# A change to a kernel

A Trainium2 kernel in raw Bass. Each change is traced through the code before it is run; then its result is given, and at the end why.

## The inputs

From the reference program:

~~~python
kernel_name = 'mk_gnn_resnorm_d2_gnn_r8_a61ec8'
~~~

The reference program's inputs, by name, type and shape:

~~~text
x: float32 [384, 1024]
src: int32 [6528]
dst: int32 [6528]
edge_type_5: int32 [6528]
L0_gnn_edge_type_weights: float32 [4]
L0_gnn_wq: float32 [1024, 1024]
L0_gnn_bq: float32 [1024]
L0_gnn_wk: float32 [1024, 1024]
L0_gnn_bk: float32 [1024]
L0_gnn_wv: float32 [1024, 1024]
L0_gnn_bv: float32 [1024]
L0_gnn_wiq: float32 [1024, 1024]
L0_gnn_biq: float32 [1024]
L0_gnn_wik: float32 [1024, 1024]
L0_gnn_bik: float32 [1024]
L0_gnn_wiv: float32 [1024, 1024]
L0_gnn_biv: float32 [1024]
L0_gnn_wo: float32 [1024, 1024]
L0_gnn_bo: float32 [1024]
L1_gnn_rms_w: float32 [1024]
L1_gnn_W_down: float32 [1024, 256]
L1_gnn_Wl: float32 [256, 256]
L1_gnn_Wr: float32 [256, 256]
L1_gnn_att: float32 [4, 64]
L1_gnn_W_up: float32 [256, 1024]
~~~

## The kernel

This version passes the check below. Parts that the changes do not touch are left out, as marked.

~~~python
from contextlib import ExitStack
import numpy as np
import concourse.bass as bass
from concourse import mybir
F32 = mybir.dt.float32
F32R = mybir.dt.float32r
I32 = mybir.dt.int32
U32 = mybir.dt.uint32
BF16 = mybir.dt.bfloat16
ALU = mybir.AluOpType
ACT = mybir.ActivationFunctionType
AX = mybir.AxisListType
P = 128
N = 384
NT = N // P
F = 1024
FT = F // P
H0, D0 = 16, 64
SCALE0 = 1.0 / 8.0
H1, D1 = 4, 64
HID = H1 * D1
HG = HID + H1
E = 6528
ET = E // P
GT = 3
EG = ET // GT
MASK_TILES = 30
MASK_LAG = 10
NN = N * N
FAR = -2.0e37
PIECES = [(0, slice(0, N * H1 // 2)), (0, slice(N * H1 // 2, N * H1)), (1, slice(0, N * H1)), (2, slice(0, N * H1))]
SLOPE = 0.2
EPS_LN = 1e-5
EPS_RMS = 1e-6
EPS_DEN = 1e-16
V0, V2_, K0, K2_, Q0, Q2_, O0, DOWN, LR, UP, CHUNKS = 0, 8, 16, 24, 32, 40, 48, 56, 58, 59, 61
XP = 4
RAW = 3
RING = 4
AHEAD = 3
HALF = [slice(0, F // 2), slice(F // 2, F)]
FT_ORDER = [6, 7, 0, 1, 2, 3, 4, 5]
BQ, BK, BV, BIQ, BIK, RMSW = range(6)
def evac_number(g):
    if g < V2_:
        return g
    if g < O0:
        return g - 8
    return 40 + g - DOWN
def gnn(nc, w_stream, xT, x, cols, biv, bo, etw, att, edges, srcL, dstL, out):
    ctx = ExitStack()
    with ctx:
        def sb(name, shape, dt):
            return ctx.enter_context(nc.sbuf_tensor(name, shape, dt))
        def sem(name):
            return ctx.enter_context(nc.semaphore(name))
        psum = ctx.enter_context(nc.psum_tensor("psum", [P, 8, 512], F32))
        bank = [psum[:, i, :] for i in range(8)]
        tab_mask = [nc.dram_tensor(f"tab_mask{i}", [NN + P, 1], F32, kind="Internal").ap() for i in range(2)]
        tab_count = nc.dram_tensor("tab_count", [NN + P, 1], F32, kind="Internal").ap()
        tab_score = [nc.dram_tensor(f"tab_score{i}", [NN + P, H1], F32, kind="Internal").ap() for i in range(2)]
# ... lines 62 to 100 left out
        K = 1024
        ARENA = 138 * K
        base = nc.sbuf_base
        ctx.enter_context(nc.sbuf_tensor("arena", [P, ARENA // 4], F32))
        def at(name, offset, shape, dt):
            return nc.alloc_sbuf_tensor_at(name, shape, dt, offset=base + offset)
# ... lines 107 to 113 left out
        k2_lo = at("k2_lo", 60 * K, [P, FT, N], F32R)
        v2_hi = at("v2_hi", 72 * K, [P, NT, F], F32R)
        v2_lo = at("v2_lo", 84 * K, [P, NT, F], F32R)
        q2_hi = at("q2_hi", 96 * K, [P, 2, N], F32R)
# ... lines 118 to 173 left out
        v2_done = sem("v2_done")
        v2_sum = sem("v2_sum")
        v2_hi_ready = sem("v2_hi_ready")
        v2_lo_ready = sem("v2_lo_ready")
        consts = sem("consts")
# ... lines 179 to 221 left out
        g_hi_ready = sem("g_hi_ready")
        lr_hi_ready = sem("lr_hi_ready")
        lr_lo_ready = sem("lr_lo_ready")
        rows_loaded = sem("rows_loaded")
        square_ready = sem("square_ready")
        onehot_ready = sem("onehot_ready")
        onehot_last_ready = sem("onehot_last_ready")
        msg_done = sem("msg_done")
        z_ready = sem("z_ready")
        z_used = sem("z_used")
        score_part = sem("score_part")
        score_ready = sem("score_ready")
        score_put = [sem(f"score_put{i}") for i in range(2)]
        scores_loaded = [sem(f"scores_loaded{i}") for i in range(len(PIECES))]
        max1_ready = sem("max1_ready")
        exp1_done = sem("exp1_done")
        sum1_ready = sem("sum1_ready")
        p1_ready = sem("p1_ready")
        t1_done = sem("t1_done")
        at_hi_ready = sem("at_hi_ready")
        at_lo_ready = sem("at_lo_ready")
        av1_done = sem("av1_done")
        o2_hi_ready = sem("o2_hi_ready")
        o2_lo_ready = sem("o2_lo_ready")
        up_done = sem("up_done")
        norm_ready = sem("norm_ready")
        x2_ready = sem("x2_ready")
        x2_last = sem("x2_last")
        stored = sem("stored")
        block = ctx.enter_context(nc.Block())
        def tile_ahead(h):
            return h // 2 + 1 if h % 2 == 0 and h < H0 - 2 else None
        def chunk_ahead(h):
            return Q2_ + AHEAD + (1 if h == 0 else (h + 3) // 2) if h == 0 or h % 2 == 1 and h < H0 - 2 else None
        def rows(h):
            return slice(64 * (h % 2), 64 * (h % 2) + 64)
        def xT_raw_sum(i):
            return xT_raw[:].rearrange("p k n -> p (k n)")[:, 512 * i:512 * i + 512]
        def w_slot(w, wo, down, g):
            if DOWN <= g < LR:
                return down[:, g - DOWN, :]
            if O0 + RING <= g < DOWN - 1:
                return wo[:, g - O0 - RING, :]
            return w[:, (O0 if g == DOWN - 1 else g) % RING, :]
        def wait_free(eng, g):
            if DOWN <= g < LR:
                eng.wait_ge(av_done, H0)
            elif g == UP + 1:
                wait_used(eng, O0 + RING)
            elif O0 + RING <= g < DOWN - 1:
                wait_used(eng, Q2_ + FT - 1)
            elif g == DOWN - 1:
                wait_used(eng, O0)
            elif g >= RING:
                wait_used(eng, g - RING)
        def wait_used(eng, g):
            if V2_ <= g < K0:
                eng.wait_ge(v2_done, g - V2_ + 1 if g < K0 - 1 else FT + NT - 1)
            elif O0 <= g < O0 + RING:
                eng.wait_ge(out0_part, g - O0 + 1)
            elif O0 + RING <= g < DOWN:
                eng.wait_ge(out0_done, 2 * NT)
            else:
                eng.wait_ge(proj_done, evac_number(g) + 1)
        @block.sync
        def _(eng):
            def load_chunk(g):
                if g >= RAW:
                    eng.wait_ge(w_hi_ready, g - RAW + 1)
                    eng.wait_ge(w_lo_ready, g - RAW + 1)
                eng.dma_start(w_raw[:, g % RAW, :], w_stream[g]).then_inc(w_loaded[g % RAW], 16)
            for c in range(XP):
                s = slice(2 * c, 2 * c + 2)
                eng.dma_start(xT_raw[:, s, :], xT[:, s, :]).then_inc(x_loaded[c], 16)
                if c == 0:
                    eng.dma_start(w_raw[:, 0, HALF[0]], w_stream[0][:, HALF[0]]).then_inc(half_loaded, 16)
                    eng.dma_start(w_raw[:, 0, HALF[1]], w_stream[0][:, HALF[1]]).then_inc(w_loaded[0], 16)
                    eng.dma_start(ints[:], edges).then_inc(small_loaded, 16)
                    eng.dma_start(w4[:], etw.partition_broadcast(P)).then_inc(small_loaded, 16)
                    eng.dma_start(colv[:], cols).then_inc(small_loaded, 16)
            load_chunk(1)
            for g in range(2, CHUNKS):
                if g == V2_ + 1:
                    eng.dma_start(bias_row[:], biv.partition_broadcast(P)).then_inc(biv_loaded, 16)
                if g == V2_ + 2:
                    eng.wait_ge(consts, 3)
                    eng.dma_start(tab_count[0:NN, :].rearrange("(r p m) o -> p r (m o)", p=P, m=N), diag[:]) \
                       .then_inc(count_filled, 16)
                    eng.dma_start(tab_count[NN:NN + P, :], diag[:, 0, 0:1]).then_inc(count_filled, 16)
                if V2_ + 4 <= g < V2_ + 6:
                    eng.wait_ge(far_ready, 1)
                    eng.dma_start(tab_score[g - V2_ - 4][0:NN, :].rearrange("(p m) h -> p (m h)", p=P), far[:]) \
                       .then_inc(score_filled, 16)
                if g == V2_ + 6:
                    eng.dma_start(xn[:], x.rearrange("(r p) f -> p r f", p=P)).then_inc(xn_loaded, 16)
                if g == K0 + 7:
                    eng.wait_ge(v2_sum, 6)
                    eng.dma_start(bias_row[:], bo.partition_broadcast(P)).then_inc(bo_loaded, 16)
                load_chunk(g)
                if g == DOWN + 1:
                    eng.wait_ge(av_done, H0)
                    eng.dma_start(src_row[:], srcL.partition_broadcast(P)).then_inc(rows_loaded, 16)
                    eng.dma_start(dst_row[:], dstL.partition_broadcast(P)).then_inc(rows_loaded, 16)
                    eng.wait_ge(xb_ready, 1)
                    eng.dma_start(att_row[:], att.partition_broadcast(P)).then_inc(att_loaded, 16)
            for i in range(2):
                eng.wait_ge(score_put[i], 16 * ((ET + NT + 1 - i) // 2))
            eng.wait_ge(msg_done, GT * (EG + 1))
            for r, half in PIECES:
                for sc, tab in zip((sc0, sc1), tab_score):
                    rows_r = tab[r * P * N:(r + 1) * P * N, :].rearrange("(p s) h -> p (s h)", p=P)
                    eng.dma_start(sc[:, r, half], rows_r[:, half]).then_inc(scores_loaded[PIECES.index((r, half))], 16)
            for r in range(NT - 1):
                eng.wait_ge(x2_ready, r + 1)
                eng.dma_start(out[r * P:(r + 1) * P, :], xn[:, r, :]).then_inc(stored, 16)
            for c in range(2):
                s = slice(512 * c, 512 * c + 512)
                eng.wait_ge(x2_last, c + 1)
                eng.dma_start(out[N - P:N, s], xn[:, NT - 1, s]).then_inc(stored, 16)
            eng.wait_ge(stored, 16 * (NT + 1))
        @block.gpsimd
        def _(eng):
            eng.memset(ident[:], 0.0).then_inc(pool_step, 1)
            eng.memset(later_mask[:], 0.0).then_inc(pool_step, 1)
            eng.memset(diag[:], 0.0).then_inc(pool_step, 1)
            eng.iota(node_id[:], pattern=[[P, NT]], base=0, channel_multiplier=1,
                     allow_small_or_imprecise_dtypes=True)
            eng.iota(neg_last_id[:], pattern=[[0, 1]], base=-P * (NT - 1), channel_multiplier=-1,
                     allow_small_or_imprecise_dtypes=True)
            eng.iota(dump_row[:], pattern=[[0, 1]], base=NN, channel_multiplier=1,
                     allow_small_or_imprecise_dtypes=True)
            for r in range(NT):
                eng.iota(self_idx[:, r:r + 1], pattern=[[0, 1]], base=r * P * (N + 1), channel_multiplier=N + 1)
            eng.wait_ge(pool_step, 3)
            eng.affine_select(out=ident[:], in_=ident[:], compare_op=ALU.not_equal, fill=1.0,
                              base=0, pattern=[[-1, P]], channel_multiplier=1).then_inc(consts, 1)
            eng.affine_select(out=later_mask[:], in_=later_mask[:], compare_op=ALU.is_ge, fill=1.0,
                              base=0, pattern=[[-1, P]], channel_multiplier=1).then_inc(consts, 1)
            eng.affine_select(out=diag[:], in_=diag[:], compare_op=ALU.not_equal, fill=1.0,
                              base=0, pattern=[[P, NT], [-1, N]], channel_multiplier=1).then_inc(consts, 1)
            eng.memset(far[:, 0:NN // P], FAR).then_inc(pool_step, 1)
            eng.wait_ge(pool_step, 4)
            eng.wait_ge(consts, 3)
            eng.dma_start(tab_mask[1][0:NN, :].rearrange("(p m) o -> p (m o)", p=P), far[:, 0:NN // P]) \
               .then_inc(tab_filled, 16)
            eng.memset(far[:, NN // P:], FAR).then_inc(far_ready, 1)
            eng.wait_ge(wsp_ready, 1)
            eng.affine_select(out=init_mask[:], in_=sp[:, 2, 3:4].unsqueeze(2).to_broadcast([P, NT, N]),
                              compare_op=ALU.is_equal, fill=FAR, base=0, pattern=[[P, NT], [-1, N]],
                              channel_multiplier=1).then_inc(init_ready, 1)
            eng.wait_ge(init_ready, 1)
            eng.dma_start(tab_mask[0][0:NN, :].rearrange("(r p m) o -> p r (m o)", p=P, m=N), init_mask[:]) \
               .then_inc(tab_filled, 16)
            eng.wait_ge(tab_filled, 32)
            for step in range(MASK_LAG + ET - MASK_TILES):
                for i, t in enumerate((step, MASK_TILES + step - MASK_LAG)):
                    first, end = (0, MASK_TILES) if i == 0 else (MASK_TILES, ET)
                    if not first <= t < end:
                        continue
                    eng.wait_ge(idx_ready, t // GT + 1)
                    if t > first:
                        eng.wait_ge(mask_put[i], 16 * (t - first))
                    eng.indirect_dma_start(tab_mask[i], bass.IndirectOffsetOnAxis(ap=idx0[:, t:t + 1].bitcast(U32), axis=0),
                                           wedge[:, t:t + 1], None).then_inc(mask_put[i], 16)
            eng.wait_ge(mask_put[0], 16 * MASK_TILES)
            eng.wait_ge(mask_put[1], 16 * (ET - MASK_TILES))
            eng.wait_ge(v2_lo_ready, 6)
            for i, dst in enumerate((mask, mask_more)):
                eng.dma_start(dst[:], tab_mask[i][0:NN, :].rearrange("(r p m) o -> p r (m o)", p=P, m=N)) \
                   .then_inc(mask_loaded, 16)
            eng.wait_ge(xn_loaded, 16)
            eng.wait_ge(bo_loaded, 16)
            for r in range(NT):
                ins = eng.tensor_tensor(xn[:, r, :], xn[:, r, :], bias_row[:], ALU.add)
            ins.then_inc(xb_ready, 1)
            eng.wait_ge(count_filled, 32)
            eng.wait_ge(same_ready, EG)
            for t in range(ET):
                if t >= 1:
                    eng.wait_ge(count_put, 16 * t)
                eng.indirect_dma_start(tab_count, bass.IndirectOffsetOnAxis(ap=idx1[:, t:t + 1].bitcast(U32), axis=0),
                                       same[:, t:t + 1], None, compute_op=ALU.add).then_inc(count_put, 16)
            eng.wait_ge(count_put, 16 * ET)
            eng.dma_start(count[:], tab_count[0:NN, :].rearrange("(r p m) o -> p r (m o)", p=P, m=N)) \
               .then_inc(count_loaded, 16)
            eng.wait_ge(score_filled, 32)
            for t in range(NT + ET):
                if t % GT == 0:
                    eng.wait_ge(score_ready, t // GT + 1)
                if t >= 2:
                    eng.wait_ge(score_put[t % 2], 16 * (t // 2))
                ix = self_idx[:, t:t + 1] if t < NT else idx1[:, t - NT:t - NT + 1]
                eng.indirect_dma_start(tab_score[t % 2], bass.IndirectOffsetOnAxis(ap=ix.bitcast(U32), axis=0),
                                       score_e[:, t, :], None).then_inc(score_put[t % 2], 16)
        @block.scalar
        def _(eng):
            def split(g):
                if g >= CHUNKS:
                    return
                eng.wait_ge(w_loaded[g % RAW], 16 * (g // RAW + 1))
                wait_free(eng, g)
                eng.activation(w_slot(w_hi, wo_hi, down_hi, g), w_raw[:, g % RAW, :], ACT.Copy).then_inc(w_hi_ready, 1)
            def evac(g, dst, bias):
                n = evac_number(g)
                eng.wait_ge(proj_done, n + 1)
                eng.activation(dst, bank[n % 2][:, 0:N], ACT.Identity, bias=bias).then_inc(evac_hi, 1)
            def count_same(j):
                eng.wait_ge(eq_ready, j + 1)
                if j >= 2:
                    eng.wait_ge(same_ready, j - 1)
                for i in range(GT):
                    t = GT * j + i
                    ins = eng.activation(eq_copy[:, j % 2, i, :], eq[:, j % 2, i, :], ACT.Copy, accum_out=same[:, t:t + 1])
                ins.then_inc(same_ready, 1)
            for c in range(XP):
                s = slice(2 * c, 2 * c + 2)
                eng.wait_ge(x_loaded[c], 16)
                eng.activation(xT_hi[:, s, :], xT_raw[:, s, :], ACT.Copy).then_inc(xhi_ready, 1)
                if c < 2:
                    eng.wait_ge((half_loaded, w_loaded[0])[c], 16)
                    eng.activation(w_hi[:, 0, HALF[c]], w_raw[:, 0, HALF[c]], ACT.Copy) \
                       .then_inc((half_hi_ready, w_hi_ready)[c], 1)
            for g in range(1, AHEAD):
                split(g)
            eng.wait_ge(softplus_in, 1)
            eng.activation(sp[:, 1, :], sp[:, 0, :], ACT.Exp, scale=-1.0).then_inc(act_step, 1)
            eng.wait_ge(act_step, 1)
            eng.activation(sp[:, 2, :], sp[:, 1, :], ACT.Ln, bias=1.0).then_inc(softplus_log, 1)
            eng.wait_ge(small_loaded, 48)
            for g in range(V0, V2_):
                split(g + AHEAD)
                evac(g, a_hi[:, g - V0, :], colv[:, BV, g - V0:g - V0 + 1])
                if g >= V0 + 2:
                    count_same(g - V0 - 2)
            for g in range(V2_, K0):
                split(g + AHEAD)
                count_same(g - V0 - 2)
            for i, g in enumerate(range(K0, K2_)):
                split(g + AHEAD)
                if i < 6:
                    eng.wait_ge(v2_sum, i + 1)
                    r, c = divmod(i, 2)
                    eng.activation(v2_hi[:, r, 512 * c:512 * c + 512], xT_raw_sum(i), ACT.Copy).then_inc(v2_hi_ready, 1)
                evac(g, a_hi[:, g - K0, :], colv[:, BK, g - K0:g - K0 + 1])
                if g - V0 - 2 < EG:
                    count_same(g - V0 - 2)
            eng.wait_ge(tab_filled, 32)
            eng.wait_ge(score_filled, 32)
            for g in range(K2_, Q0):
                split(g + AHEAD)
                evac(g, k2_hi[:, g - K2_, :], colv[:, BIK, g - K2_:g - K2_ + 1])
            for g in range(Q0, Q2_):
                split(g + AHEAD)
                evac(g, a_hi[:, g - Q0, :], colv[:, BQ, g - Q0:g - Q0 + 1])
            split(Q2_ + AHEAD)
            evac(Q2_, q2_hi[:, 0, :], colv[:, BIQ, 0:1])
            def out_hi(k):
                eng.wait_ge(av_done, k + 1)
                eng.activation(oT_hi[rows(k), k // 2, :], bank[7][rows(k), 0:N], ACT.Copy).then_inc(oT_hi_ready, 1)
            def prob_hi(k, i):
                c = NT * k + i
                eng.wait_ge(t_done, c + 1)
                eng.activation(pt_hi[:, k % 2, i, :], bank[5 + c % 2][:, 0:N], ACT.Copy).then_inc(pt_hi_ready, 1)
            def exponential(h, r):
                eng.wait_ge(s_ready, NT * h + r + 1)
                eng.activation(s_buf[:, h % 2, r, :], s_buf[:, h % 2, r, :], ACT.Exp, scale=-1.0,
                               bias=neg_max[:, h, r:r + 1], accum_out=row_sum[:, h, r:r + 1]).then_inc(exp_done, 1)
            for h in range(H0 + 1):
                if h >= 2:
                    out_hi(h - 2)
                if h >= 1:
                    prob_hi(h - 1, 0)
                    prob_hi(h - 1, 1)
                if h < H0:
                    exponential(h, 0)
                if h >= 1:
                    prob_hi(h - 1, 2)
                if h < H0:
                    exponential(h, 1)
                    exponential(h, 2)
                if (t := tile_ahead(h)) is not None:
                    evac(Q2_ + t, q2_hi[:, t % 2, :], colv[:, BIQ, t:t + 1])
                if (g := chunk_ahead(h)) is not None:
                    split(g)
                if h == H0 - 1:
                    split(O0 + RING)
            split(O0 + RING + 1)
            out_hi(H0 - 1)
            for g in range(O0 + RING + 2, LR):
                split(g)
            for r in range(NT):
                eng.wait_ge(var_ready, r + 1)
                eng.activation(st1[:, r, 2:4], st1[:, r, 0:2], ACT.Sqrt).then_inc(std_ready, 1)
            for n, ft in enumerate(FT_ORDER):
                eng.wait_ge(bt_done, n + 1)
                eng.activation(b_hi[:, ft, :], bank[ft][:, 0:N], ACT.Copy, scale=colv[:, RMSW, ft:ft + 1]).then_inc(b_hi_ready, 1)
            eng.wait_ge(rows_loaded, 32)
            def onehots_last(g, u, first=False):
                if not first:
                    eng.wait_ge(onehot_last_ready, g)
                for s, row in enumerate((src_row, dst_row)):
                    eng.activation(square[:, s, :], row[:, bass.ds(GT * P * g, GT * P)], ACT.Square,
                                   bias=neg_last_id[:, 0:1]).then_inc(square_ready, 1)
                for s in range(2):
                    eng.wait_ge(square_ready, 2 * g + s + 1)
                    ins = eng.activation(onehot[:, u, NT * s + NT - 1, :], square[:, s, :], ACT.Relu, scale=-1.0, bias=1.0)
                ins.then_inc(onehot_last_ready, 1)
            split(LR)
            onehots_last(0, 0, first=True)
            for f in range(2):
                eng.wait_ge(proj_done, evac_number(DOWN + f) + 1)
                eng.activation(h_hi[:, f, :], bank[6 + f][:, 0:N], ACT.Copy).then_inc(evac_hi, 1)
            for r in range(NT):
                eng.wait_ge(lr_done, r + 1)
                eng.activation(lr_hi[:, r, :, 0:HID], bank[2 + r].rearrange("p (s f) -> p s f", s=2), ACT.Copy) \
                   .then_inc(lr_hi_ready, 1)
            for r in range(NT):
                eng.wait_ge(g_ready, r + 1)
                eng.activation(lr_hi[:, r, :, HID:HG], g_att[:, r, :].rearrange("p (s h) -> p s h", s=2), ACT.Copy) \
                   .then_inc(g_hi_ready, 1)
                if r == 0:
                    onehots_last(1, 1)
            def positive_part(g, u, buffered):
                for i in range(GT):
                    eng.wait_ge(msg_done, GT * g + i + 1)
                    if buffered:
                        eng.wait_ge(z_used, g - 1)
                    eng.activation(z_buf[:, u, i, :], bank[GT * u + i][:, 0:HID], ACT.Relu, scale=1.0 - SLOPE) \
                       .then_inc(z_ready, 1)
            positive_part(0, 0, False)
            positive_part(1, 1, False)
            onehots_last(2, 0)
            with eng.Fori(2, EG - 2, 2) as g0:
                for u in range(2):
                    positive_part(g0 + u, u, True)
                    onehots_last(g0 + u + 1, 1 - u)
            positive_part(EG - 1, 0, True)
            positive_part(EG, 1, True)
            split(UP)
            split(UP + 1)
            def exponential1(r):
                eng.wait_ge(max1_ready, r + 1)
                for h in range(H1):
                    eng.activation(p1[:, r, h, :], sc0[:, r, :].rearrange("p (s h) -> p h s", h=H1)[:, h, :], ACT.Exp,
                                   bias=m1[:, r, 1, h:h + 1]).then_inc(exp1_done, 1)
            def normalise1(r):
                for h in range(H1):
                    eng.wait_ge(sum1_ready, 2 * r + h // 2 + 1)
                    eng.activation(p1[:, r, h, :], p1[:, r, h, :], ACT.Copy, scale=m1[:, r, 3, h:h + 1]).then_inc(p1_ready, 1)
            exponential1(0)
            normalise1(0)
# ... lines 573 to 576 left out
            for h in range(H1 + 2):
                if h < H1:
                    for i in range(NT):
                        c = NT * h + i
                        eng.wait_ge(t1_done, c + 1)
                        eng.activation(at_hi[:, h, i, :], bank[c % 6][:, 0:N], ACT.Copy).then_inc(at_hi_ready, 1)
                if h >= 2:
                    k = h - 2
                    eng.wait_ge(av1_done, k + 1)
                    eng.activation(o2_hi[rows(k), k // 2, :], bank[6 + k % 2][rows(k), 0:N], ACT.Copy).then_inc(o2_hi_ready, 1)
            def norm2(r):
                eng.wait_ge(norm_ready, r + 1)
                eng.activation(xn[:, r, :], xn[:, r, :], ACT.Identity, scale=st1[:, r, 4:5], bias=st1[:, r, 5:6]) \
                   .then_inc(x2_ready, 1)
# ... lines 591 to 596 left out
        def _(eng):
            steps = [0]
            def link(ins):
                steps[0] += 1
                ins.then_inc(dve_step, 1)
                eng.wait_ge(dve_step, steps[0])
            def split(g):
                if g >= CHUNKS:
                    return
                eng.wait_ge(w_hi_ready, g + 1)
                eng.tensor_tensor(w_slot(w_lo, wo_lo, down_lo, g), w_raw[:, g % RAW, :], w_slot(w_hi, wo_hi, down_hi, g).bitcast(F32),
                                  ALU.subtract).then_inc(w_lo_ready, 1)
            def evac(g, dst, hi, bias):
                n = evac_number(g)
                eng.wait_ge(evac_hi, n + 1)
                eng.scalar_tensor_tensor(out=dst, in0=bank[n % 2][:, 0:N], scalar=bias, in1=hi.bitcast(F32),
                                         op0=ALU.add, op1=ALU.subtract).then_inc(evac_lo, 1)
            def dedupe(j):
                if j >= EG:
                    return
                s = slice(GT * j, GT * j + GT)
                b = bank[6 + j % 2][:, 0:GT * P].rearrange("p (t e) -> p t e", t=GT)
                eng.wait_ge(keyrow_ready, j + 1)
                if j >= 2:
                    eng.wait_ge(same_ready, j - 1)
                eng.tensor_tensor(eq[:, j % 2, :, :], b, key0[:, s].unsqueeze(2).to_broadcast([P, GT, P]),
                                  ALU.is_equal).then_inc(eq_ready, 1)
                eng.wait_ge(eq_ready, j + 1)
                link(eng.tensor_tensor(eql[:], eq[:, j % 2, :, :], later_mask[:].unsqueeze(1).to_broadcast([P, GT, P]),
                                       ALU.mult))
                link(eng.tensor_reduce(later[:, s], eql[:], AX.X, ALU.add))
                link(eng.tensor_scalar(keep[:, s], later[:, s], 0.0, None, ALU.is_equal))
                eng.tensor_tensor(gap[:, 0, s], gap[:, 0, s], keep[:, s], ALU.mult)
                link(eng.tensor_tensor(gap[:, 1, s], gap[:, 1, s], keep[:, s], ALU.mult))
                eng.tensor_scalar(idx0[:, s], gap[:, 0, s], dump_row[:, 0:1], None, ALU.add)
                eng.tensor_scalar(idx1[:, s], gap[:, 1, s], dump_row[:, 0:1], None, ALU.add).then_inc(idx_ready, 1)
            for c in range(XP):
                s = slice(2 * c, 2 * c + 2)
                eng.wait_ge(xhi_ready, c + 1)
                eng.tensor_tensor(xT_lo[:, s, :], xT_raw[:, s, :], xT_hi[:, s, :].bitcast(F32),
                                  ALU.subtract).then_inc(xlo_ready, 1)
                if c < 2:
                    eng.wait_ge((half_hi_ready, w_hi_ready)[c], 1)
                    eng.tensor_tensor(w_lo[:, 0, HALF[c]], w_raw[:, 0, HALF[c]], w_hi[:, 0, HALF[c]].bitcast(F32),
                                      ALU.subtract).then_inc((half_lo_ready, w_lo_ready)[c], 1)
            eng.wait_ge(small_loaded, 48)
            eng.tensor_copy(srcf[:], ints[:, 0, :])
            eng.tensor_copy(dstf[:], ints[:, 1, :])
            link(eng.tensor_copy(typf[:], ints[:, 2, :]))
            eng.scalar_tensor_tensor(out=key0[:], in0=srcf[:], scalar=float(N), in1=dstf[:], op0=ALU.mult,
                                     op1=ALU.add).then_inc(keys_ready, 1)
            link(eng.scalar_tensor_tensor(out=key1[:], in0=dstf[:], scalar=float(N), in1=srcf[:], op0=ALU.mult,
                                          op1=ALU.add))
            eng.scalar_tensor_tensor(out=sp[:, 0, :], in0=w4[:], scalar=-1.0, in1=w4[:], op0=ALU.mult,
                                     op1=ALU.max).then_inc(softplus_in, 1)
            for g in range(1, AHEAD):
                split(g)
            eng.wait_ge(consts, 3)
            eng.tensor_copy(ident_r[:], ident[:]).then_inc(ident_ready, 1)
            eng.wait_ge(softplus_log, 1)
            link(eng.scalar_tensor_tensor(out=sp[:, 3, :], in0=w4[:], scalar=0.0, in1=sp[:, 2, :], op0=ALU.max,
                                          op1=ALU.add))
            eng.tensor_scalar(sp[:, 2, :], sp[:, 3, :], 1.0 / SCALE0, None, ALU.mult).then_inc(wsp_ready, 1)
            eng.wait_ge(wsp_ready, 1)
            def edge_values():
                eng.tensor_scalar(gap[:, 0, :], key0[:], dump_row[:, 0:1], None, ALU.subtract)
                eng.tensor_scalar(gap[:, 1, :], key1[:], dump_row[:, 0:1], None, ALU.subtract)
                link(eng.tensor_scalar(wedge[:], typf[:], 0.0, sp[:, 2, 3:4], ALU.is_equal, ALU.mult))
                for k in range(1, 5):
                    link(eng.tensor_scalar(wtmp[:], typf[:], float(k), sp[:, 2, k - 1:k], ALU.is_equal, ALU.mult))
                    link(eng.tensor_tensor(wedge[:], wedge[:], wtmp[:], ALU.add))
            for g in range(V0, V2_):
                split(g + AHEAD)
                if g >= V0 + 2:
                    dedupe(g - V0 - 2)
                evac(g, a_lo[:, g - V0, :], a_hi[:, g - V0, :], colv[:, BV, g - V0:g - V0 + 1])
                if g == V0:
                    edge_values()
            for g in range(V2_, K0):
                split(g + AHEAD)
                dedupe(g - V0 - 2)
            def v2_add(i):
                r, c = divmod(i, 2)
                eng.wait_ge(v2_done, FT + r)
                eng.tensor_tensor(xT_raw_sum(i), bank[i], bias_row[:, 512 * c:512 * c + 512], ALU.add).then_inc(v2_sum, 1)
            def v2_low(i):
                r, c = divmod(i, 2)
                eng.wait_ge(v2_hi_ready, i + 1)
                eng.tensor_tensor(v2_lo[:, r, 512 * c:512 * c + 512], xT_raw_sum(i),
                                  v2_hi[:, r, 512 * c:512 * c + 512].bitcast(F32), ALU.subtract).then_inc(v2_lo_ready, 1)
            eng.wait_ge(biv_loaded, 16)
            v2_add(0)
            v2_add(1)
            for i, g in enumerate(range(K0, K2_)):
                split(g + AHEAD)
                dedupe(g - V0 - 2)
                if i + 2 < 6:
                    v2_add(i + 2)
                if 1 <= i <= 6:
                    v2_low(i - 1)
                evac(g, a_lo[:, g - K0, :], a_hi[:, g - K0, :], colv[:, BK, g - K0:g - K0 + 1])
            eng.wait_ge(tab_filled, 32)
            eng.wait_ge(score_filled, 32)
            for g in range(K2_, Q0):
                split(g + AHEAD)
                evac(g, k2_lo[:, g - K2_, :], k2_hi[:, g - K2_, :], colv[:, BIK, g - K2_:g - K2_ + 1])
            for g in range(Q0, Q2_):
                split(g + AHEAD)
                evac(g, a_lo[:, g - Q0, :], a_hi[:, g - Q0, :], colv[:, BQ, g - Q0:g - Q0 + 1])
                if g >= Q2_ - NT:
                    r = g - Q2_ + NT
                    eng.wait_ge(mask_loaded, 32)
                    link(eng.scalar_tensor_tensor(out=mask[:, r, :], in0=mask_more[:, r, :], scalar=FAR, in1=mask[:, r, :],
                                                  op0=ALU.is_equal, op1=ALU.mult))
                    link(eng.scalar_tensor_tensor(out=mask_more[:, r, :], in0=mask_more[:, r, :], scalar=FAR,
                                                  in1=mask_more[:, r, :], op0=ALU.not_equal, op1=ALU.mult))
                    link(eng.tensor_tensor(mask[:, r, :], mask[:, r, :], mask_more[:, r, :], ALU.add))
            split(Q2_ + AHEAD)
            evac(Q2_, q2_lo[:, 0, :], q2_hi[:, 0, :], colv[:, BIQ, 0:1])
            def out_lo(k):
                eng.wait_ge(oT_hi_ready, k + 1)
                eng.tensor_tensor(oT_lo[rows(k), k // 2, :], bank[7][rows(k), 0:N],
                                  oT_hi[rows(k), k // 2, :].bitcast(F32), ALU.subtract).then_inc(oT_lo_ready, 1)
            def prob_lo(k, i):
                c = NT * k + i
                eng.wait_ge(pt_hi_ready, c + 1)
                eng.tensor_tensor(pt_lo[:, k % 2, i, :], bank[5 + c % 2][:, 0:N], pt_hi[:, k % 2, i, :].bitcast(F32),
                                  ALU.subtract).then_inc(pt_lo_ready, 1)
            def score(h, r):
                eng.wait_ge(qk_done, NT * h + r + 1)
                eng.tensor_tensor_reduce(s_buf[:, h % 2, r, :], bank[2 + r][:, 0:N], mask[:, r, :], -SCALE0,
                                         -FAR, ALU.add, ALU.min, neg_max[:, h, r:r + 1]).then_inc(s_ready, 1)
            for h in range(H0 + 1):
                if h >= 2:
                    out_lo(h - 2)
                if h >= 1:
                    prob_lo(h - 1, 0)
                if h < H0:
                    score(h, 0)
                if h >= 1:
                    prob_lo(h - 1, 1)
                if h < H0:
                    score(h, 1)
                    score(h, 2)
                if h >= 1:
                    prob_lo(h - 1, 2)
                if h < H0:
                    eng.wait_ge(exp_done, NT * (h + 1))
                    link(eng.reciprocal(inv_sum[:, h, :], row_sum[:, h, :]))
                    for r in range(NT):
                        ins = eng.tensor_scalar(s_buf[:, h % 2, r, :], s_buf[:, h % 2, r, :], inv_sum[:, h, r:r + 1],
                                                None, ALU.mult)
                    ins.then_inc(p_ready, 1)
                if (t := tile_ahead(h)) is not None:
                    evac(Q2_ + t, q2_lo[:, t % 2, :], q2_hi[:, t % 2, :], colv[:, BIQ, t:t + 1])
                if (g := chunk_ahead(h)) is not None:
                    split(g)
                if h == H0 - 1:
                    split(O0 + RING)
            split(O0 + RING + 1)
            out_lo(H0 - 1)
            for g in range(O0 + RING + 2, LR):
                split(g)
            def residual(r, done, between=lambda: None):
                for c in range(2):
                    eng.wait_ge(done, 2 * r + c + 1)
                    s = slice(512 * c, 512 * c + 512)
                    link(eng.tensor_tensor(xn[:, r, s], bank[2 * r + c], xn[:, r, s], ALU.add))
                    ins = eng.bn_stats(stats[:, r, c, :], xn[:, r, s])
                    if c == 0:
                        between()
                link(ins)
                link(eng.bn_aggr(mv[:, r, :], stats[:, r, :, :]))
            eng.wait_ge(xb_ready, 1)
            for r in range(NT):
                residual(r, out0_done)
                link(eng.tensor_scalar(st1[:, r, 0:1], mv[:, r, 1:2], EPS_LN, None, ALU.add))
                eng.scalar_tensor_tensor(out=st1[:, r, 1:2], in0=st1[:, r, 0:1], scalar=EPS_RMS, in1=mv[:, r, 1:2],
                                         op0=ALU.mult, op1=ALU.add).then_inc(var_ready, 1)
                eng.wait_ge(std_ready, r + 1)
                link(eng.reciprocal(st1[:, r, 4:6], st1[:, r, 2:4]))
                eng.tensor_scalar(xs[:, r, :], xn[:, r, :], mv[:, r, 0:1], st1[:, r, 5:6], ALU.subtract, ALU.mult) \
                   .then_inc(xs_ready, 1)
            def onehots(g, u):
                for s, row in enumerate((src_row, dst_row)):
                    for r in range(NT - 1):
                        ins = eng.tensor_scalar(onehot[:, u, NT * s + r, :], row[:, bass.ds(GT * P * g, GT * P)],
                                                node_id[:, r:r + 1], None, ALU.is_equal)
                ins.then_inc(onehot_ready, 1)
            for n, ft in enumerate(FT_ORDER):
                eng.wait_ge(b_hi_ready, n + 1)
                eng.scalar_tensor_tensor(out=b_lo[:, ft, :], in0=bank[ft][:, 0:N], scalar=colv[:, RMSW, ft:ft + 1],
                                         in1=b_hi[:, ft, :].bitcast(F32), op0=ALU.mult, op1=ALU.subtract) \
                   .then_inc(b_lo_ready, 1)
            split(LR)
# ... lines 792 to 799 left out
            def g_low(r):
                eng.wait_ge(g_hi_ready, r + 1)
                eng.tensor_tensor(lr_lo[:, r, :, HID:HG], g_att[:, r, :].rearrange("p (s h) -> p s h", s=2),
                                  lr_hi[:, r, :, HID:HG].bitcast(F32), ALU.subtract).then_inc(lr_lo_ready, 1)
# ... lines 804 to 815 left out
            def group_scores(g, u):
                eng.wait_ge(z_ready, GT * (g + 1))
                eng.tensor_tensor(za_buf[:, u, :, :], z_buf[:, u, :, :], att_row[:].unsqueeze(1).to_broadcast([P, GT, HID]),
                                  ALU.mult).then_inc(z_used, 1)
                eng.wait_ge(z_used, g + 1)
                part = score_e[:, bass.ds(GT * g, GT), :]
                eng.tensor_reduce(part, za_buf[:, u, :, :].rearrange("p t (h d) -> p t h d", h=H1), AX.X,
                                  ALU.add).then_inc(score_part, 1)
                eng.wait_ge(score_part, g + 1)
                eng.scalar_tensor_tensor(out=part, in0=psum[:, GT * u:GT * u + GT, HID:HG], scalar=SLOPE, in1=part,
                                         op0=ALU.mult, op1=ALU.add).then_inc(score_ready, 1)
# ... lines 827 to 841 left out
            def maxima1(r):
                pieces = [(i, half) for i, (tile, half) in enumerate(PIECES) if tile == r]
                for n, (i, half) in enumerate(pieces):
                    eng.wait_ge(scores_loaded[i], 32)
                    link(eng.tensor_tensor(sc0[:, r, half], sc0[:, r, half], sc1[:, r, half], ALU.max))
                    top = m1[:, r, 0, :] if len(pieces) == 1 else m1_part[:, n, :]
                    link(eng.tensor_reduce(top, sc0[:, r, half].rearrange("p (s h) -> p h s", h=H1), AX.X, ALU.max))
                if len(pieces) == 2:
                    link(eng.tensor_tensor(m1[:, r, 0, :], m1_part[:, 0, :], m1_part[:, 1, :], ALU.max))
                eng.tensor_scalar(m1[:, r, 1, :], m1[:, r, 0, :], -1.0, None, ALU.mult).then_inc(max1_ready, 1)
            def sums1(r):
                for pair in range(2):
                    two = slice(2 * pair, 2 * pair + 2)
                    for h in range(2 * pair, 2 * pair + 2):
                        eng.wait_ge(exp1_done, H1 * r + h + 1)
                        ins = eng.tensor_tensor_reduce(p1[:, r, h, :], p1[:, r, h, :], count[:, r, :], 1.0, 0.0,
                                                       ALU.mult, ALU.add, m1[:, r, 2, h:h + 1])
                    link(ins)
                    link(eng.tensor_scalar(m1[:, r, 2, two], m1[:, r, 2, two], EPS_DEN, None, ALU.add))
                    eng.reciprocal(m1[:, r, 3, two], m1[:, r, 2, two]).then_inc(sum1_ready, 1)
# ... lines 862 to 880 left out
            def finish(r):
                eng.wait_ge(std_ready, NT + r + 1)
                link(eng.reciprocal(st1[:, r, 4:5], st1[:, r, 2:3]))
                eng.scalar_tensor_tensor(out=st1[:, r, 5:6], in0=mv[:, r, 0:1], scalar=-1.0, in1=st1[:, r, 4:5],
                                         op0=ALU.mult, op1=ALU.mult).then_inc(norm_ready, 1)
            for r in range(NT):
                if r == 0:
                    residual(r, up_done)
                else:
                    residual(r, up_done, lambda: finish(r - 1))
                eng.tensor_scalar(st1[:, r, 0:1], mv[:, r, 1:2], EPS_LN, None, ALU.add).then_inc(var_ready, 1)
# ... lines 892 to 899 left out
        def _(eng):
            def product(dst, a, b, start, stop):
                eng.matmul(dst, a[0], b[0], start=start, stop=False)
                eng.matmul(dst, a[0], b[1], start=False, stop=False)
                return eng.matmul(dst, a[1], b[0], start=False, stop=stop)
            def chunk(g, f):
                return w_slot(w_hi, wo_hi, down_hi, g)[:, f], w_slot(w_lo, wo_lo, down_lo, g)[:, f]
            def wait_chunk(g):
                eng.wait_ge(w_hi_ready, g + 1)
                eng.wait_ge(w_lo_ready, g + 1)
            def free_bank(g):
                n = evac_number(g)
                if n >= 2:
                    eng.wait_ge(evac_lo, n - 1)
            def project(g, src, kts, inputs_evac=None):
                b = bank[evac_number(g) % 2][:, 0:N]
                for kt in kts:
                    if inputs_evac is not None:
                        eng.wait_ge(evac_lo, inputs_evac + kt + 1)
                    mm = product(b, chunk(g, slice(kt * P, kt * P + P)), (src[0][:, kt, :], src[1][:, kt, :]),
                                 kt == 0, kt == FT - 1)
                if kts[-1] == FT - 1:
                    mm.then_inc(proj_done, 1)
            def keyrows(j):
                if not 0 <= j < EG:
                    return
                if j >= 2:
                    eng.wait_ge(idx_ready, j - 1)
                for i in range(GT):
                    t = GT * j + i
                    mm = eng.matmul(bank[6 + j % 2][:, P * i:P * i + P], key0[:, t:t + 1].to_broadcast([P, P]), ident[:],
                                    start=True, stop=True)
                mm.then_inc(keyrow_ready, 1)
            every = list(range(FT))
            for g in range(V0, V2_):
                if g == V0:
# ... lines 936 to 942 left out
                    eng.wait_ge(consts, 1)
                else:
                    wait_chunk(g)
                    free_bank(g)
                    project(g, (xT_hi, xT_lo), every)
                keyrows(g - V0 - 1)
            for g in range(V2_, K0):
                kt = g - V2_
                wait_chunk(g)
                eng.wait_ge(evac_lo, kt + 1)
                for r in (1, 2, 0) if kt == 0 else range(NT):
                    if kt == 0 and r == 0:
                        eng.wait_ge(evac_lo, FT)
                    a = (a_hi[:, kt, r * P:r * P + P], a_lo[:, kt, r * P:r * P + P])
                    for c in range(2):
                        mm = product(bank[2 * r + c], a, chunk(g, slice(512 * c, 512 * c + 512)), kt == 0, kt == FT - 1)
                    if g == K0 - 1 or r == (0 if kt == 0 else NT - 1):
                        mm.then_inc(v2_done, 1)
                keyrows(g - V0 - 1)
            for g in range(K0, K2_):
                wait_chunk(g)
                if g < K0 + 2:
                    eng.wait_ge(v2_sum, g - K0 + 1)
                else:
                    free_bank(g)
                project(g, (xT_hi, xT_lo), every)
                keyrows(g - V0 - 1)
            for g in range(K2_, Q0):
                wait_chunk(g)
                free_bank(g)
                project(g, (a_hi, a_lo), every, evac_number(K0) if g == K2_ else None)
            for g in range(Q0, Q2_):
                wait_chunk(g)
# ... lines 976 to 985 left out
            def scores(h):
                t = h // 2
                eng.wait_ge(evac_lo, evac_number(Q2_) + t + 1)
                for r in range(NT):
                    if h >= 1:
                        eng.wait_ge(s_ready, NT * (h - 1) + r + 1)
                    q = (q2_hi[rows(h), t % 2, r * P:r * P + P], q2_lo[rows(h), t % 2, r * P:r * P + P])
                    product(bank[2 + r][:, 0:N], q, (k2_hi[rows(h), t, :], k2_lo[rows(h), t, :]), True, True) \
                        .then_inc(qk_done, 1)
            def turn(k, i):
                c = NT * k + i
                if i == 0:
                    eng.wait_ge(p_ready, k + 1)
                if c >= 2:
                    eng.wait_ge(pt_lo_ready, c - 1)
                for r in range(NT):
                    mm = eng.transpose(bank[5 + c % 2][:, r * P:r * P + P], s_buf[:, k % 2, r, i * P:i * P + P], ident[:])
                mm.then_inc(t_done, 1)
            def weigh(k):
                if k >= 1:
                    eng.wait_ge(oT_lo_ready, k)
                c = slice(k // 2 * P, k // 2 * P + P)
                for i in range(NT):
                    eng.wait_ge(pt_lo_ready, NT * k + i + 1)
                    mm = product(bank[7][:, 0:N], (v2_hi[:, i, c], v2_lo[:, i, c]),
                                 (pt_hi[:, k % 2, i, :], pt_lo[:, k % 2, i, :]), i == 0, i == NT - 1)
                mm.then_inc(av_done, 1)
            def output_part(kt, r, halves=range(2)):
                a = (oT_hi[:, kt, r * P:r * P + P], oT_lo[:, kt, r * P:r * P + P])
                for c in halves:
                    mm = product(bank[2 * r + c], a, chunk(O0 + kt, slice(512 * c, 512 * c + 512)), kt == 0, kt == FT - 1)
                return mm
            for h in range(H0 + 1):
# ... lines 1019 to 1021 left out
                if h < H0:
                    scores(h)
                else:
                    output_part(0, 1)
                if h >= 1:
# ... lines 1027 to 1032 left out
                elif h < H0 - 3:
# ... lines 1034 to 1038 left out
                    project(Q2_ + t, (a_hi, a_lo), every[first:first + 4])
                else:
                    kt = h - (H0 - 3)
                    wait_chunk(O0 + kt)
# ... lines 1043 to 1052 left out
            for r in range(NT):
                for c in range(2):
                    for kt in range(RING, FT):
                        if r == 0 and c == 0:
                            wait_chunk(O0 + kt)
                            eng.wait_ge(oT_lo_ready, 2 * kt + 2)
# ... lines 1059 to 1086 left out
            def messages(b, parts):
                for n, (hot, s, r) in enumerate(parts):
                    eng.matmul(b, hot, lr_hi[:, r, s, :], start=(n == 0), stop=False)
                    mm = eng.matmul(b, hot, lr_lo[:, r, s, :], start=False, stop=(n == len(parts) - 1))
                mm.then_inc(msg_done, 1)
            def group_messages(g, u, banks_used):
                eng.wait_ge(onehot_ready, g)
                eng.wait_ge(onehot_last_ready, g)
                if banks_used:
                    eng.wait_ge(score_ready, g - 1)
                for i in range(GT):
                    messages(bank[GT * u + i][:, 0:HG],
                             [(onehot[:, 1 - u, NT * s + r, i * P:i * P + P], s, r) for s in range(2) for r in range(NT)])
# ... lines 1100 to 1106 left out
            def turn1(h):
                eng.wait_ge(p1_ready, H1 * (NT - 1) + h + 1)
                for i in range(NT):
                    c = NT * h + i
                    if c >= 6:
                        eng.wait_ge(at_lo_ready, c - 5)
                    for r in range(NT):
                        mm = eng.transpose(bank[c % 6][:, r * P:r * P + P], p1[:, r, h, i * P:i * P + P], ident[:])
                    mm.then_inc(t1_done, 1)
            def weigh1(k):
                if k >= 2:
                    eng.wait_ge(o2_lo_ready, k - 1)
                c = slice(k // 2 * P, k // 2 * P + P)
                for i in range(NT):
                    eng.wait_ge(at_lo_ready, NT * k + i + 1)
                    mm = product(bank[6 + k % 2][:, 0:N], (lr_hi[:, i, 0, c], lr_lo[:, i, 0, c]),
                                 (at_hi[:, k, i, :], at_lo[:, k, i, :]), i == 0, i == NT - 1)
                mm.then_inc(av1_done, 1)
# ... lines 1125 to 1138 left out
def kernel(**inputs):
# ... lines 1140 to 1142 left out
    def by_out_tile(wT):
        i, o = wT.shape
        return wT.reshape(i // P, P, o // P, P).transpose(2, 1, 0, 3).reshape(o // P, P, -1)
    def by_in_tile(wT):
        return wT.reshape(wT.shape[0] // P, P, -1)
# ... lines 1148 to 1167 left out
    args = [nc.dram_tensor(f"in_{k}", v.shape, mybir.dt.from_np(v.dtype), kind="ExternalInput").ap()
            for k, v in arrays.items()]
    out = nc.dram_tensor("out_x", (N, F), F32, kind="ExternalOutput").ap()
# ... lines 1171 to 1174 left out
~~~

## The check

Each version is built for the chip and then run in the instruction-level simulator with its race detector on. The run must end, and the outputs must be finite and agree with the reference within bounds. A version can fail by a data race, a semaphore race, a deadlock, NaN or inf, wrong values, a read of memory that it has not written, or a refusal by the build. The simulator fills memory that was never written with NaN and refuses most reads of bytes that still belong to an earlier tile.

## Change 1, to the kernel above

~~~diff
--- before.py
+++ after.py
@@ -314,7 +314,7 @@
                        .then_inc(score_filled, 16)
                 if g == V2_ + 6:
                     eng.dma_start(xn[:], x.rearrange("(r p) f -> p r f", p=P)).then_inc(xn_loaded, 16)
-                if g == K0 + 7:
+                if g == K2_ + 4:
                     eng.wait_ge(v2_sum, 6)
                     eng.dma_start(bias_row[:], bo.partition_broadcast(P)).then_inc(bo_loaded, 16)
                 load_chunk(g)
@@ -458,10 +458,11 @@
                 count_same(g - V0 - 2)
             for i, g in enumerate(range(K0, K2_)):
                 split(g + AHEAD)
-                if i < 6:
-                    eng.wait_ge(v2_sum, i + 1)
-                    r, c = divmod(i, 2)
-                    eng.activation(v2_hi[:, r, 512 * c:512 * c + 512], xT_raw_sum(i), ACT.Copy).then_inc(v2_hi_ready, 1)
+                if i >= 1 and i != 3:
+                    piece = i - 1 if i < 3 else i - 2
+                    eng.wait_ge(v2_sum, piece + 1)
+                    r, c = divmod(piece, 2)
+                    eng.activation(v2_hi[:, r, 512 * c:512 * c + 512], xT_raw_sum(piece), ACT.Copy).then_inc(v2_hi_ready, 1)
                 evac(g, a_hi[:, g - K0, :], colv[:, BK, g - K0:g - K0 + 1])
                 if g - V0 - 2 < EG:
                     count_same(g - V0 - 2)
@@ -690,10 +691,10 @@
             for i, g in enumerate(range(K0, K2_)):
                 split(g + AHEAD)
                 dedupe(g - V0 - 2)
-                if i + 2 < 6:
-                    v2_add(i + 2)
-                if 1 <= i <= 6:
-                    v2_low(i - 1)
+                if 3 <= i < 7:
+                    v2_add(i - 1)
+                if i >= 2:
+                    v2_low(i - 2)
                 evac(g, a_lo[:, g - K0, :], a_hi[:, g - K0, :], colv[:, BK, g - K0:g - K0 + 1])
             eng.wait_ge(tab_filled, 32)
             eng.wait_ge(score_filled, 32)
~~~

### Trace

1. The hunks, in diff order.
 - Sync queue: the `bo` load into `bias_row`, with its `eng.wait_ge(v2_sum, 6)`, moves from g == K0 + 7 = 23 to g == K2_ + 4 = 28.
 - Scalar queue, K0 loop (i = 0..7, g = 16..23): the `v2_hi` pieces move. They read `xT_raw_sum(piece)`, write `v2_hi`, wait on `v2_sum` and increment `v2_hi_ready`.
 - Vector queue, same loop: `v2_add` (PSUM banks 2..5 into `xT_raw`) and `v2_low` (into `v2_lo`) move to later trips.

2. Which pieces run, and are all six covered once?
 - Scalar: i=0 none, i=1 piece 0, i=2 piece 1, i=3 none, i=4 piece 4-2=2, i=5 piece 3, i=6 piece 4, i=7 piece 5.
 - Vector adds: 0 and 1 before the loop, then i=3 add 2, i=4 add 3, i=5 add 4, i=6 add 5.
 - Vector lows: i=2 low 0, i=3 low 1, up to i=7 low 5.
 Every set is 0..5 in increasing order. Thresholds `piece + 1` and `i + 1` inside `v2_low` therefore still name the right increment. `v2_sum`, `v2_hi_ready` and `v2_lo_ready` all still end at 6.

3. Can scalar and vector block each other?
 - Scalar i=1 and i=2 need `v2_sum` 1 and 2, both produced before vector's loop.
 - Vector i=2 `v2_low(0)` needs `v2_hi_ready` 1, from scalar i=1.
 - Vector i=3 runs add 2 (`v2_sum` 3), then low 1, which needs hi 2 from scalar i=2.
 - Scalar i=4 needs `v2_sum` 3, from vector i=3. Vector i=4 makes sum 4, then low 2 needs hi 3, issued by scalar in i=4 ahead of its `evac`.
 - Scalar i=6 needs sum 5 (vector i=5). Vector i=6 makes sum 6, then low 4 needs hi 5 from scalar i=6.
 - Scalar i=7 needs sum 6 (vector i=6), and vector low 5 then has hi 6.
 Each wait points at an earlier trip, or at an earlier statement of the same trip. No cycle arises here.

4. Does the interleaving with `dedupe` and `count_same` survive? EG = 17. Vector runs `dedupe(14)`, `dedupe(15)`, `dedupe(16)` at i=0,1,2, ahead of `v2_low` in the trip. `dedupe(16)` waits `same_ready` 15, given by scalar's `count_same(14)` at i=0. Scalar `count_same(16)` at i=2 waits `eq_ready` 17, issued by vector at i=2 before `v2_low(0)`. Scalar piece 1 at i=2 needs only sum 2, already there. Closed.

5. Does the sync queue's wait for `v2_sum` 6 starve the producer of chunks? `v2_add(5)` is now in vector i=6, behind `split(22 + 3)` = chunk 25, which needs `w_loaded` for 25. At the old position g=23 that would hang, since chunks 23 to 25 would not be issued. At g=28, `load_chunk(27)` has already been issued. Its own wait is `w_hi_ready` and `w_lo_ready` at 27-3+1 = 25, meaning chunk 24 split, done by both engines at i=5. Scalar's `split(25)` at i=6 calls `wait_free`, so `proj_done` for chunk 21, whose projection needs chunk 21 and free bank 1. That bank comes from `evac(19)` at vector i=3. None of these need chunk 28. Scalar i=7 splits 26 and the first K2_ trip splits 27, also loaded. The two edits match.

6. Does anything need `bo_loaded` before sync reaches 28? Gpsimd waits for it only after the mask loads. Vector's `mask_loaded` wait at g=37 depends on those loads, which precede the `bo_loaded` wait in gpsimd's order. The mask loads wait `v2_lo_ready` 6, from vector i=7, with no link back to sync's wait. `tab_filled` and `score_filled` come from earlier gpsimd work and from sync at g=12 and 13. No cycle.

7. Is `bias_row` overwritten while still read? All six `v2_add` read it, each incrementing `v2_sum` at completion, and the DMA follows a wait for 6. `biv_loaded` precedes add 0. Gpsimd reads the `bo` contents behind `bo_loaded`. Ordered.

8. PSUM: banks 2..5 now hold V2 results until vector i=6. Which writer could reach them? Projections at K0..K2_ use `bank[evac_number(g) % 2]`, banks 0 and 1. `keyrows` uses 6 and 7. The tensor queue's first K0 projections wait `v2_sum` 1 and 2, which free banks 0 and 1 after adds 0 and 1, unchanged. The next printed writer of banks 2..4 is `scores`, behind `evac_lo` of `evac_number(Q2_)` + 1 = 33, and bank 5 is `turn`, behind `p_ready`. Both are increments of vector instructions after `v2_add(5)`. The Trainium skill's PSUM page calls the VectorE queue strict FIFO. Different banks mean no collision with the projections.

9. `xT_raw` now stays live until `v2_low(5)` at i=7. The adds write it behind the tensor work of `v2_done`, whose chain follows the `xT_hi` and `xT_lo` splits that read the raw data. Where `mask` lies is left out of view, but its loads wait `v2_lo_ready` 6, so they come after every raw read. Could a K2_ evacuation into `k2_hi` overlay it? The placement is left out, yet `project(K2_)` waits up to `evac_lo` = 8 + 7 + 1 = 16, which is vector's `evac(23)` after `v2_low(5)`. Scalar and vector evacuations of K2_ are thus later regardless.

10. `v2_hi` and `v2_lo` at 72K..96K: both are written later than before, so any earlier tenant has more room. The only printed reader is `weigh`, behind `pt_lo_ready`, a vector increment after `v2_low(5)`, which itself waited for `v2_hi_ready` 6. Data is present. `v2_low` piece n subtracts exactly the piece n that scalar rounded, so values are unchanged. No operand, dtype or size is new.

11. Weighing. The riskiest points are the later `v2_add(5)` against sync's wait, closed by `if g == K2_ + 4` letting chunks 23..27 go first, and the longer life of `xT_raw`, closed by `eng.wait_ge(v2_lo_ready, 6)` and by the K2_ projection's `evac_lo` wait. No fault follows from the printed lines; the forecast is a pass, with left-out arena placements as the residue of doubt.

Verdict before the run: it passes the check (chance of passing: 94 in 100).

### Result

The version passed the check.

## Why change 1 passed

A near version deadlocked:

~~~text
DeadlockException: Deadlock detected!
simulate(): machine quiescent with 52 timeline(s) still parked — deadlock:
  core 0 I-1253: parked on SemWait { wait: SyncWait { sync_type: semaphore, id: 111, ant_name: Some("w_loaded2"), wait_mode: sem_ge_imm, wait_value: Some(128), wait_reg: None }, receive_overhead_ns: 4 }
  core 0 I-183: parked on SemWait { wait: SyncWait { sync_type: semaphore, id: 123, ant_name: Some("v2_sum"), wait_mode: sem_ge_imm, wait_value: Some(6), wait_reg: None }, receive_overhead_ns: 0 }
[cut]
~~~

From that version to this one:

~~~diff
--- before.py
+++ after.py
@@ -315,5 +315,5 @@
                 if g == V2_ + 6:
                     eng.dma_start(xn[:], x.rearrange("(r p) f -> p r f", p=P)).then_inc(xn_loaded, 16)
-                if g == K0 + 7:
+                if g == K2_ + 4:
                     eng.wait_ge(v2_sum, 6)
                     eng.dma_start(bias_row[:], bo.partition_broadcast(P)).then_inc(bo_loaded, 16)
~~~

The riskiest point is the sync queue's `eng.wait_ge(v2_sum, 6)`, which stands before every later chunk load. The sixth sum is now `v2_add(5)` in vector trip i=6, behind `split(25)`, so chunks up to 25 must be loaded without that wait. `if g == K2_ + 4:` puts the wait at g=28, after `load_chunk(27)`.

The near version kept `if g == K0 + 7:`, g=23. Its message shows `v2_sum` parked at 6 and `w_loaded2` parked at 128. From the code, 128 = 16 * (23 // 3 + 1) and 23 % 3 = 2, so the second is the split of chunk 23, which scalar reaches in trip i=4. Vector's `split(23)` needs that scalar split, and stands before `v2_add(3)`, so `v2_sum` stays at 3. Sync cannot issue chunk 23 until the sum is 6: a cycle.

In the starting kernel g=23 was safe, because `v2_add(i + 2)` made the sixth sum at i=3, behind only `split(22)`. The rule comes from the code: a wait before a load on an in-order queue must not need work behind that load. `bias_row` stays protected, since the wait for 6 still precedes its overwrite.

The trace in hindsight. The forecast was right. Step 5 decided it: "At the old position g=23 that would hang" is what the near version's run shows. The parked split is chunk 23, within the step's "chunks 23 to 25". One side claim is false: step 10 calls `weigh` the only printed reader of `v2_hi` and `v2_lo`, but `v2_low` also reads `v2_hi`. Its `eng.wait_ge(v2_hi_ready, i + 1)` orders that read, so the verdict does not change. Recounts agree: pieces 0..5 once each, `proj_done` for chunk 21 resting on `evac(19)`, `evac_lo` 16 after `v2_low(5)`, and 33 for the first `scores`. Steps 8 to 10 rest partly on left-out lines (arena placement, some tensor-queue code); the pass settles those doubts for the simulator. A run on a chip is not run.

To carry over. When work that feeds a semaphore is moved later in an in-order loop, find each queue that waits for its final value ahead of further loads, and check that the last increment needs none of the loads behind that wait.
